# A change to a kernel

A Trainium2 kernel in raw Bass. Each change is traced through the code before it is run; then its result is given, and at the end why.

## The inputs

From the reference program:

~~~python
kernel_name = 'mk_conv_preact_d2_conv_nhwc64_e7ce08'
_drawn_inputs = setup_inputs
def setup_inputs(seed: int = 0):
    np.random.seed(seed)
    _w = jnp.asarray
    def _rec_inputs():
        import jax
        import jax.numpy as jnp
        _gk = jax.random.key(seed)
        x = -0.000125 + 0.9999 * jax.random.normal(jax.random.fold_in(_gk, 1), (8, 256, 256, 64), jnp.float32)
        return x
    x = _rec_inputs()
    def _L0_conv_setup():
        import jax, jax.numpy as jnp
        import numpy as np
        MODES = 12
        IN_C = 64
        OUT_C = 64
        key = jax.random.key(seed)
        k1, k2, k3 = jax.random.split(key, 3)
        x = jax.random.normal(k1, (8, 256, 256, IN_C), dtype=jnp.float32)
        w_real = jax.random.normal(k2, (IN_C, OUT_C, MODES, MODES), dtype=jnp.float32) * 0.01
        w_imag = jax.random.normal(k3, (IN_C, OUT_C, MODES, MODES), dtype=jnp.float32) * 0.01
        return {'x': x, 'w_real': w_real, 'w_imag': w_imag}
    _L0_conv_all = _L0_conv_setup()
    _L0_conv_in = {k: v for k, v in _L0_conv_all.items() if k in ('w_real', 'w_imag', )}
    del _L0_conv_all
    def _L1_conv_setup():
        import jax, jax.numpy as jnp
        import numpy as np
        M0F, M0B, M1 = (16, 16, 17)
        key = jax.random.key(seed)
        k1, k2, k3 = jax.random.split(key, 3)
        X = jax.random.normal(k1, (16, 128, 128, 64), dtype=jnp.float32)
        kernel_re = jax.random.uniform(k2, (32, 17, 64, 64), dtype=jnp.float32)
        kernel_im = jax.random.uniform(k3, (32, 17, 64, 64), dtype=jnp.float32)
        return {'X': X, 'kernel_re': kernel_re, 'kernel_im': kernel_im}
    _L1_conv_all = _L1_conv_setup()
    _L1_conv_in = {k: v for k, v in _L1_conv_all.items() if k in ('kernel_re', 'kernel_im', )}
    del _L1_conv_all
    return {
        "x": x,
        "L0_conv_w_real": _L0_conv_in["w_real"],
        "L0_conv_w_imag": _L0_conv_in["w_imag"],
        "L1_conv_kernel_re": _L1_conv_in["kernel_re"],
        "L1_conv_kernel_im": _L1_conv_in["kernel_im"],
    }
def setup_inputs(seed=0):
    import zlib
    import numpy as np
    out = dict(_drawn_inputs(seed))
    spreads = {}
    factors = {'L0_conv_w_real': 4.281, 'L0_conv_w_imag': 4.268}
    for name, (base, spread) in spreads.items():
        noise = np.random.default_rng([zlib.crc32(name.encode()), seed]).standard_normal(out[name].shape)
        drawn = base * np.exp(spread * noise) if base else spread * noise
        out[name] = jnp.asarray(drawn.astype(out[name].dtype))
    for name, factor in factors.items():
        out[name] = (out[name] * factor).astype(out[name].dtype)
    return out
~~~

## The kernel

This version passes the check below. Parts that the changes do not touch are left out, as marked.

~~~python
from contextlib import ExitStack
import numpy as np
import concourse.bass as bass
from concourse import mybir
F32 = mybir.dt.float32
F32R = mybir.dt.float32r
ALU = mybir.AluOpType
ACT = mybir.ActivationFunctionType
AX = mybir.AxisListType
B, H, W, C = 8, 256, 256, 64
P = 128
HT = H // P
WF, WH = 2, W // 2
M0 = 12
MR, NR = 17, 17
MX = 2 * (MR - 1)
MODES = MX * NR
NPIX = H * W
G = C // 2
EPS = 1e-5
SLOTS = 8
WS = WH // SLOTS
SLOT = HT * WF * WS * C
WT = 8
TILES = WH // WT
HB = 2 * MR
NE, NO = NR // 2 + 1, NR // 2
CG = 4
GROUPS = C // CG
BANK = 512
CHUNK = 16
CHUNKS = MODES // CHUNK
KG = CHUNK // 4
WIDE = 4
QG = 8
QGROUPS = -(-HB // QG)
PIECES = SLOTS // 2
PW = 2 * WS
ZG = BANK // (WF * PW)
ZGROUPS = C // ZG
FT = SLOTS * HT * WF * 2
PT = FT // PIECES
ZBANKS = (2, 3, 0, 1)
LOW = 64
def columns(names_widths):
    at, out = 0, {}
    for name, width in names_widths:
        out[name] = (at, width)
        at += width
    return out, at
EARLY, EARLY_W = columns([("rows", HT * WF * 2 * HB), ("even", 2 * NE), ("odd", 2 * NO), ("turn", P), ("flip", P),
                          ("flipturn", P), ("minus_j", P), ("place_re", P), ("place_im", P), ("place_conj", P),
                          ("pair", P), ("pair_top", P), ("spread", P), ("ones", 1), ("eps", 1), ("minus_n_top", 1),
                          ("two_top", 1)])
STEPS = ["group_sums", "mean0", "meansq_x", "mean0_sq", "var0", "inv0", "dc0", "staged0", "staged0_dc", "y0_a",
         "y0_b", "yh", "yh_dc", "cross", "cross_yh", "add_dc", "quad", "dquad", "add_modes", "seed_n0", "seed",
         "mean1", "var1_part", "mean1_sq", "var1", "inv1", "inv1n", "add_n0", "add_conj", "dc1"]
AFTER = {name: i + 1 for i, name in enumerate(STEPS)}
LATE, LATE_W = columns([("ident", P)])
BACK, BACK_W = columns([("rows_high", HT * P), ("rows_low", HT * P), ("cols_high", W), ("cols_low", W)])
def rounded(a):
    bits = np.asarray(a, np.float32).view(np.uint32).astype(np.uint64)
    return ((bits + 0x7FF + ((bits >> 12) & 1)) & 0xFFFFF000).astype(np.uint32).view(np.float32).astype(np.float64)
def constants():
    early, late = np.zeros((P, EARLY_W)), np.zeros((P, LATE_W))
    def put(t, where, name, value, row=0):
        a, w = where[name]
        value = value.reshape(value.shape[0], -1)
        t[row:row + value.shape[0], a:a + value.shape[1]] = value
    m, n, h = np.arange(MR), np.arange(NR), np.arange(H)
    angle = 2 * np.pi * ((h[:, None] * m[None, :]) % H) / H
    basis = np.stack([np.cos(angle), np.sin(angle)], -1)
    rows = np.zeros((P, HT, WF, 2, MR, 2))
    for ht in range(HT):
        for wf in range(WF):
            for odd in range(2):
                rows[:, ht, wf, odd] = basis[ht * P:(ht + 1) * P] * (-1 if wf and odd else 1)
    put(early, EARLY, "rows", rows)
    put(early, EARLY, "even", basis[:WH, 0::2].transpose(0, 2, 1))
    put(early, EARLY, "odd", basis[:WH, 1::2].transpose(0, 2, 1))
    eye, none = np.eye(C), np.zeros((C, C))
    blocks = {"turn": [[none, -eye], [eye, none]], "flip": [[eye, none], [none, -eye]],
              "flipturn": [[none, eye], [eye, none]], "minus_j": [[none, eye], [-eye, none]]}
    for name, b in blocks.items():
        put(early, EARLY, name, np.block(b).T)
    put(early, EARLY, "place_re", np.hstack([0.5 * eye, none]))
    put(early, EARLY, "place_im", np.hstack([none, 0.5 * eye]))
    put(early, EARLY, "place_conj", np.hstack([none, -0.5 * eye]))
    pair = np.kron(np.eye(G), np.ones((2, 2))) / (2 * NPIX)
    put(early, EARLY, "pair", np.block([[pair, pair], [pair, pair]]))
    put(early, EARLY, "pair_top", np.block([[pair, pair], [none, none]]))
    put(early, EARLY, "spread", np.tile(np.kron(np.eye(G), np.ones((1, 2))), (1, 2)) / (2 * NPIX))
    put(early, EARLY, "ones", np.ones((P, 1)))
    put(early, EARLY, "eps", np.full((P, 1), EPS))
    top = np.repeat([1.0, 0.0], C)[:, None]
    put(early, EARLY, "minus_n_top", -NPIX * top)
    put(early, EARLY, "two_top", 2 * top)
    put(late, LATE, "ident", np.eye(P))
    back = np.zeros((P, BACK_W))
    weight = np.where(n == 0, 1.0, 2.0)[:, None]
    for name, value in (("rows", basis.transpose(1, 2, 0).reshape(HB, H)),
                        ("cols", (basis.transpose(2, 1, 0) * weight).reshape(2 * NR, W))):
        high = rounded(value)
        for row in (0, LOW):
            put(back, BACK, name + "_high", high, row)
            put(back, BACK, name + "_low", rounded(value - high), row)
    return early.astype(np.float32), late.astype(np.float32), back.astype(np.float32)
def spectral_layers(nc, x, w_re, w_im, k_re, k_im, early_c, late_c, back_c, out):
    ctx = ExitStack()
    with ctx:
        def sem(name):
            return ctx.enter_context(nc.semaphore(name))
        place = [1152]
        def sb(name, width, dtype=F32, at=None):
            here = place[0] if at is None else at
            if at is None:
                place[0] += -(-width * 4 // 32) * 32
            return nc.alloc_sbuf_tensor_at(name, [P, width], dtype, offset=here)
# ... lines 119 to 129 left out
        banks = ctx.enter_context(nc.psum_tensor("banks", [P, 8, BANK], F32))
        def const(name, rows=P):
            t, where = (early, EARLY) if name in EARLY else (late, LATE)
            a, w = where[name]
            return t[0:rows, a:a + w]
        def split(name, a=0, w=None):
            at, width = BACK[name]
            return back[:, at + a:at + a + (w or width)]
        xs = ring[:, :].rearrange("p (s ht wf w c) -> p s ht wf w c", s=SLOTS, ht=HT, wf=WF, w=WS)
        xpos = ring[:, :].rearrange("p (hf pos g two) -> p hf g pos two", hf=2, g=G, two=2)
        xmv = xm[:, :].rearrange("p (m n b) -> p m n b", n=NR, b=B)
        def part(a, w, rows=P):
            return arena[0:rows, a:a + w], a + w
# ... lines 143 to 157 left out
        sumsqv = sumsq.rearrange("p (b g) -> p b g", b=B)
        L0 = M0 * M0
        w0, at0 = part(0, C * L0)
        xs0, at0x = part(at0, L0 * 2 * B)
        y0, at1 = part(at0x, L0 * 2 * B, C)
        yh, at1 = part(at1, L0 * B)
        tmp, at1 = part(at1, L0 * B)
        w0v = w0.rearrange("p (o f) -> p o f", f=L0)
        xs0v = xs0.rearrange("p (m n v b) -> p m n v b", m=M0, n=M0, v=2)
        xs0f = xs0.rearrange("p (f v b) -> p f v b", v=2, b=B)
        y0v = y0.rearrange("p (m n vb) -> p m n vb", m=M0, n=M0)
        y0f = y0.rearrange("p (f v b) -> p f v b", v=2, b=B)
        res, atr = part(0, MODES * 2 * B, C)
# ... lines 171 to 177 left out
        assert at3 <= arena.shape[1]
        rawv = raw.rearrange("p (k g ri e j) -> p k g ri e j", k=2, g=KG, ri=2, e=2)
        raw2v = raw2.rearrange("p (k g e rj) -> p k g e rj", k=2, g=KG, e=2)
        ktv = kt.rearrange("p (k f i) -> p k f i", k=2, f=CHUNK)
        xstv = xst.rearrange("p (k f v b) -> p k f v b", k=2, f=CHUNK, v=2)
# ... lines 183 to 189 left out
        def vec(i, rows=P):
            return small[0:rows, i * B:(i + 1) * B]
        gsum, mean0, mean0_sq, var0, std0, inv0, dc0, quad, dquad = (vec(i) for i in range(9))
        mean1, mean1_sq, var1, std1, inv1, inv1n, meansq_x = (vec(i) for i in range(9, 16))
        row_basis_loaded, consts_loaded, back_loaded = sem("row_basis_loaded"), sem("consts_loaded"), sem("back_loaded")
        pads_cleared = sem("pads_cleared")
# ... lines 196 to 201 left out
        w0_loaded = sem("w0_loaded")
        pe_mix, act_mix, dve_mix = sem("pe_mix"), sem("act_mix"), sem("dve_mix")
        y0_done, y0_stored = sem("y0_done"), sem("y0_stored")
        res_cleared = sem("res_cleared")
        k_loaded = [sem(f"k_loaded{i}") for i in range(2)]
        regrouped_act, regrouped_dve = sem("regrouped_act"), sem("regrouped_dve")
        kt_done, kt_act, kt_dve = sem("kt_done"), sem("kt_act"), sem("kt_dve")
        staged, turned_done, turned_stored = sem("staged"), sem("turned_done"), sem("turned_stored")
        mixed, summed = sem("mixed"), sem("summed")
# ... lines 211 to 221 left out
        def _(sp):
            a = EARLY["rows"][1]
            sp.dma_start(early[:, 0:a], early_c[:, 0:a]).then_inc(row_basis_loaded, 16)
            def load_x(b, s):
                for ht in range(HT):
                    src = x_dram[bass.ds(b, 1), s, ht].rearrange("b p wf n -> p (b wf) n")
                    sp.dma_start(xs[:, s, ht].rearrange("p wf w c -> p wf (w c)"), src).then_inc(x_loaded[s], 16)
# ... lines 229 to 246 left out
            def load_k(k, i):
                for ri in range(2):
                    src = k_dram[ri][k] if isinstance(k, int) else \
                        k_dram[ri][bass.ds(k, 1)].rearrange("k p g ej -> p (k g) ej")
                    sp.dma_start(rawv[:, i, :, ri].rearrange("p g e j -> p g (e j)"), src).then_inc(k_loaded[i], 16)
            sp.wait_ge(y0_done, 5)
            load_k(0, 0)
            load_k(1, 1)
            with sp.Fori(1, CHUNKS // 2) as kk:
                for i in range(2):
                    sp.wait_ge(regrouped_act, (kk - 1) * 2 + i + 1)
                    sp.wait_ge(regrouped_dve, (kk - 1) * 2 + i + 1)
                    load_k(2 * kk + i, i)
            def write_out(b, s, k):
                for ht in range(HT):
                    sp.wait_ge(added, k * FT + (s * HT + ht + 1) * (FT // SLOTS // HT))
                    dst = out_dram[bass.ds(b, 1), s, ht].rearrange("b p wf n -> p (b wf) n")
                    sp.dma_start(dst, xs[:, s, ht].rearrange("p wf w c -> p wf (w c)")).then_inc(stored[s], 16)
            def image(k, b, again):
                for s in range(SLOTS):
                    write_out(b, s, k)
                    if again and s >= 2:
                        sp.wait_ge(stored[s - 2], k * 32 + 32)
                        load_x(k, s - 2)
                if again:
                    for s in (SLOTS - 2, SLOTS - 1):
                        sp.wait_ge(stored[s], k * 32 + 32)
                        load_x(k, s)
            image(0, B - 1, True)
            with sp.Fori(1, B - 1) as k:
                image(k, k - 1, True)
            image(B - 1, B - 2, False)
            for s in range(SLOTS):
                sp.wait_ge(stored[s], B * 32)
        @block.tensor
        def _(pe):
            row_basis = const("rows").rearrange("p (ht wf k) -> p ht wf k", ht=HT, wf=WF)
            def row_product(b, t, i):
                ht, wf = i // WF, i % WF
                if i == 0:
                    pe.wait_ge(x_loaded[t // 2], b * 32 + 32)
                    if not (isinstance(b, int) and b == 0 and t < 4):
                        pe.wait_ge(rows_stored, b * TILES + t - 3)
                last = nc.tensor.matmul(banks[0:2 * HB, t % 4], row_basis[:, ht, wf],
                                        xs[:, t // 2, ht, wf, (t % 2) * WT:(t % 2 + 1) * WT, :],
                                        start=(i == 0), stop=(i == HT * WF - 1))
                if i == HT * WF - 1:
                    last.then_inc(rows_done, 1)
            def turn_group(b, g, first):
# ... lines 296 to 303 left out
                for j in range(CG):
                    last = nc.tensor.transpose(banks[:, 4 + g % 2, j * 2 * HB:(j + 1) * 2 * HB],
                                               rows_f[:, g * CG + j, :], const("ident")[0:2 * HB, 0:2 * HB])
                last.then_inc(turned, 1)
            def column_mode(b, i, first, wide=False):
                if i == 0:
                    pe.wait_ge(turn_stored, b * GROUPS + GROUPS)
# ... lines 311 to 320 left out
            def complex_modes(b):
                pe.wait_ge(cols_stored, b * 2 + 2)
                for minus, mats in ((0, ("ident", "turn")), (1, ("flip", "flipturn"))):
                    for q in range(2):
                        src = cols_fv[:, q, 16:0:-1, :] if minus else cols_fv[:, q, 0:16, :]
                        last = nc.tensor.matmul(banks[:, 4 + minus, 0:MODES // 2], const(mats[q]), src,
                                                start=(q == 0), stop=(q == 1))
                    last.then_inc(modes_done, 1)
# ... lines 329 to 349 left out
            with pe.Fori(2, B) as b:
                forward(b, False)
            for g in range(GROUPS):
                turn_group(B - 1, g, False)
            for i in range(2 * MR):
                column_mode(B - 1, i, False, wide=True)
            complex_modes(B - 1)
            pe.wait_ge(sumsq_done, B)
            pe.wait_ge(cols_stored, 2 * B)
            for b in range(B):
                last = nc.tensor.matmul(banks[0:G, 6, b:b + 1], sumsqv[:, b, :], const("ones"), start=True, stop=True)
            last.then_inc(pe_mix, 1)
            pe.wait_ge(modes_stored, 2 * B)
            nc.tensor.matmul(banks[:, 7, 0:B], const("pair_top"), xm[:, 0:B], start=True, stop=True)
            pe.wait_ge(dve_mix, AFTER["group_sums"])
            nc.tensor.matmul(banks[:, 7, B:2 * B], const("spread", G), gsum[0:G], start=True, stop=True
                             ).then_inc(pe_mix, 1)
            pe.wait_ge(dve_mix, AFTER["staged0_dc"])
            for t in range(3):
                nc.tensor.matmul(banks[:, t, 0:48 * B], const("minus_j"), xs0f[:, t * 48:(t + 1) * 48, 0, :],
                                 start=True, stop=True).then_inc(pe_mix, 1)
            pe.wait_ge(w0_loaded, 64)
            for t in range(5):
                f0, f1 = t * 32, min(t * 32 + 32, L0)
                pe.wait_ge(act_mix, 2 + (f1 - 1) // 48)
                for f in reversed(range(f0, f1)):
                    a = max(f0, f - WIDE + 1)
# ... lines 377 to 379 left out
            pe.wait_ge(y0_stored, 3)
            pe.wait_ge(dve_mix, AFTER["y0_b"])
            for t in range(3):
                for v, name in enumerate(("place_re", "place_im")):
                    nc.tensor.matmul(banks[:, t, 0:48 * B], const(name, C), y0f[:, t * 48:(t + 1) * 48, v, :],
                                     start=(v == 0), stop=(v == 1))
            for v, name in enumerate(("place_re", "place_conj")):
                last = nc.tensor.matmul(banks[:, 3, 0:(M0 - 1) * B], const(name, C),
                                        y0v[:, M0 - 1:0:-1, 0, v * B:(v + 1) * B], start=(v == 0), stop=(v == 1))
            last.then_inc(pe_mix, 1)
            pe.wait_ge(dve_mix, AFTER["dquad"])
            nc.tensor.matmul(banks[:, 4, 0:B], const("pair_top"), xm[:, 0:B], start=True, stop=True)
            nc.tensor.matmul(banks[:, 4, B:2 * B], const("pair"), dquad, start=True, stop=True).then_inc(pe_mix, 1)
            def prepare(k, i, reused):
                pe.wait_ge(regrouped_act, k + 1)
                pe.wait_ge(regrouped_dve, k + 1)
                if reused:
                    pe.wait_ge(kt_act, k - 1)
                    pe.wait_ge(kt_dve, k - 1)
                for e in range(2):
                    for g in range(KG):
                        last = nc.tensor.transpose(banks[:, 2 * i + e, g * P:(g + 1) * P], raw2v[:, i, g, e, :],
                                                   const("ident"))
                    last.then_inc(kt_done, 1)
                pe.wait_ge(staged, k + 1)
                if reused:
                    pe.wait_ge(turned_stored, k - 1)
                nc.tensor.matmul(banks[:, 4 + i, 0:CHUNK * B], const("minus_j"), xstv[:, i, :, 0, :],
                                 start=True, stop=True).then_inc(turned_done, 1)
            def mix(k, i, reused):
                pe.wait_ge(kt_act, k + 1)
                pe.wait_ge(kt_dve, k + 1)
                pe.wait_ge(turned_stored, k + 1)
                if reused:
                    pe.wait_ge(summed, k - 1)
                for f in reversed(range(CHUNK)):
                    a = max(0, f - WIDE + 1)
                    last = nc.tensor.matmul(banks[0:C, 6 + i, a * 2 * B:(f + 1) * 2 * B], ktv[:, i, f],
                                            xstv[:, i, a:f + 1], start=True, stop=True)
                last.then_inc(mixed, 1)
            prepare(0, 0, False)
            prepare(1, 1, False)
            mix(0, 0, False)
            prepare(2, 0, True)
            mix(1, 1, False)
            with pe.Fori(1, CHUNKS // 2 - 1) as kk:
                prepare(2 * kk + 1, 1, True)
# ... lines 427 to 431 left out
            mix(CHUNKS - 1, 1, True)
            def turn_basis(k, j, first=False):
                if j == 0:
                    pe.wait_ge(tb_ready, k + 1)
                if j >= 4:
                    pe.wait_ge(q_low, k * QGROUPS + j - 3)
                a = j * QG * 2 * NR
                last = nc.tensor.matmul(banks[:, j % 4, 0:C], early[0:C, a:a + P], const("ident")[0:C, 0:C],
                                        start=True, stop=True)
                for c in range(1, min(QG, HB - j * QG)):
                    last = nc.tensor.transpose(banks[0:2 * NR, j % 4, c * C:(c + 1) * C], tbf[:, j * QG + c, :],
                                               const("ident")[0:C, 0:C])
                last.then_inc(q_done, 1)
            def columns_group(k, n, first=False):
                j, zg = n // ZGROUPS, n % ZGROUPS
                if n == 0:
# ... lines 448 to 459 left out
                last.then_inc(z_done, 1)
            def rows_tile(k, t, first=False):
                j, s, ht, wf, wh = t // PT, t // 8, t // 4 % 2, t // 2 % 2, t % 2
                if t % PT == 0:
# ... lines 464 to 474 left out
            def inverse(k, first, more):
                for t in range(FT):
                    j, i = t // PT, t % PT
                    rows_tile(k, t, first)
                    if j + 1 < PIECES:
                        if i % 2 == 1:
                            columns_group(k, (j + 1) * ZGROUPS + i // 2, first)
                    elif more:
                        if i < QGROUPS:
                            turn_basis(k + 1, i)
                        elif PT - 1 - ZGROUPS <= i < PT - 1:
                            columns_group(k + 1, i - (PT - 1 - ZGROUPS))
# ... lines 487 to 491 left out
            with pe.Fori(1, B - 1) as k:
                inverse(k, False, True)
            inverse(B - 1, False, False)
        @block.scalar
        def _(act):
            def store_rows(b, t, reused):
                act.wait_ge(rows_done, b * TILES + t + 1)
                if reused and t == 0:
                    act.wait_ge(turned, b * GROUPS)
                nc.scalar.copy(rows_f[:, :, t * WT:(t + 1) * WT].rearrange("k c w -> k w c"),
                               banks[0:2 * HB, t % 4, :].rearrange("k (w c) -> k w c", c=C)).then_inc(rows_stored, 1)
            def store_turned(b, g, reused):
                act.wait_ge(turned, b * GROUPS + g + 1)
                if reused and g == 0:
                    act.wait_ge(cols_done, b)
                nc.scalar.copy(rows_tv[:, :, g * CG:(g + 1) * CG].rearrange("w k c -> w c k"),
                               banks[:, 4 + g % 2, 0:CG * 2 * HB].rearrange("w (c k) -> w c k", c=CG)
                               ).then_inc(turn_stored, 1)
            def store_columns(b, reused):
                act.wait_ge(cols_done, b + 1)
                if reused:
                    act.wait_ge(modes_done, 2 * b)
                for odd, n in ((0, NE), (1, NO)):
                    nc.scalar.copy(cols_fv[:, :, :, odd::2].rearrange("p q m n -> p m q n"),
                                   banks[:, 6 + odd, 0:MR * 2 * n].rearrange("p (m q n) -> p m q n", m=MR, q=2)
                                   ).then_inc(cols_stored, 1)
            def store_modes(b):
                act.wait_ge(modes_done, 2 * b + 2)
                for minus in range(2):
                    dst = xm[:, :].rearrange("p (f b) -> p f b", b=B)[:, minus * MODES // 2:(minus + 1) * MODES // 2,
                                                                     bass.ds(b, 1)]
                    nc.scalar.copy(dst, banks[:, 4 + minus, 0:MODES // 2].rearrange("p (f b) -> p f b", b=1)
                                   ).then_inc(modes_stored, 1)
            for t in range(TILES):
                store_rows(0, t, False)
            act.wait_ge(back_loaded, 16)
            nc.scalar.copy(back[:, :], back_raw).then_inc(split_ready, 1)
            def forward(b, first):
                for g in range(GROUPS):
                    store_turned(b - 1, g, not first)
                for t in range(11):
                    store_rows(b, t, True)
                store_columns(b - 1, not first)
                for t in range(11, 13):
                    store_rows(b, t, True)
                store_modes(b - 1)
                for t in range(13, TILES):
                    store_rows(b, t, True)
            forward(1, True)
            with act.Fori(2, B) as b:
                forward(b, False)
            for g in range(GROUPS):
                store_turned(B - 1, g, True)
            store_columns(B - 1, True)
            store_modes(B - 1)
            act.wait_ge(dve_mix, AFTER["var0"])
            nc.scalar.activation(std0, var0, ACT.Sqrt, bias=const("eps")).then_inc(act_mix, 1)
            for t in range(3):
                act.wait_ge(pe_mix, 3 + t)
                nc.scalar.copy(xs0f[:, t * 48:(t + 1) * 48, 1, :],
                               banks[:, t, 0:48 * B].rearrange("p (f b) -> p f b", b=B)).then_inc(act_mix, 1)
            for t, n in ((0, 32), (2, 32), (4, 16)):
                act.wait_ge(y0_done, t + 1)
                nc.scalar.copy(y0[:, t * BANK:t * BANK + n * 2 * B], banks[0:C, 3 + t, 0:n * 2 * B]
                               ).then_inc(y0_stored, 1)
            act.wait_ge(dve_mix, AFTER["var1"])
            nc.scalar.activation(std1, var1, ACT.Sqrt, bias=const("eps")).then_inc(act_mix, 1)
            def regroup(k, i, loads, reused):
                act.wait_ge(k_loaded[i], loads * 32)
                if reused:
                    act.wait_ge(kt_done, 2 * k - 2)
                nc.scalar.copy(raw2v[:, i, :, :, 0:C], rawv[:, i, :, 0]).then_inc(regrouped_act, 1)
            def prepare(k, i, reused):
                act.wait_ge(kt_done, 2 * k + 1)
                if reused:
                    act.wait_ge(mixed, k - 1)
                nc.scalar.copy(ktv[:, i, :, 0::2], banks[:, 2 * i, :].rearrange("p (f i) -> p f i", f=CHUNK)
                               ).then_inc(kt_act, 1)
                act.wait_ge(turned_done, k + 1)
                nc.scalar.copy(xstv[:, i, :, 1, :], banks[:, 4 + i, 0:CHUNK * B].rearrange("p (f b) -> p f b", b=B)
                               ).then_inc(turned_stored, 1)
            act.wait_ge(pe_mix, 6)
            act.wait_ge(dve_mix, AFTER["seed"])
            regroup(0, 0, 1, False)
            regroup(1, 1, 1, False)
            prepare(0, 0, False)
            regroup(2, 0, 2, True)
            prepare(1, 1, False)
            with act.Fori(1, CHUNKS // 2 - 1) as kk:
                regroup(2 * kk + 1, 1, kk + 1, True)
                prepare(2 * kk, 0, True)
                regroup(2 * kk + 2, 0, kk + 2, True)
                prepare(2 * kk + 1, 1, True)
            regroup(CHUNKS - 1, 1, CHUNKS // 2, True)
            prepare(CHUNKS - 2, 0, True)
            prepare(CHUNKS - 1, 1, True)
            def turned_high(k, j):
                n = min(QG, HB - j * QG)
                act.wait_ge(q_done, k * QGROUPS + j + 1)
                nc.scalar.copy(qsv[0:2 * NR, :, j * QG:j * QG + n].rearrange("nb o k -> nb k o"),
                               banks[0:2 * NR, j % 4, 0:n * C].rearrange("nb (k o) -> nb k o", o=C)
                               ).then_inc(q_high, 1)
            def columns_high(k, n):
                j, zg = n // ZGROUPS, n % ZGROUPS
                act.wait_ge(z_done, k * PIECES * ZGROUPS + n + 1)
                nc.scalar.copy(zg_view[0:HB, j % 2, zg * ZG:(zg + 1) * ZG, :],
                               banks[0:HB, ZBANKS[n % 4], :].rearrange("p (o x) -> p o x", o=ZG)).then_inc(z_high, 1)
            def inverse(k, more):
                for n in range(ZGROUPS, PIECES * ZGROUPS):
                    columns_high(k, n)
                if more:
                    for j in range(QGROUPS):
                        turned_high(k + 1, j)
                    for n in range(ZGROUPS):
                        columns_high(k + 1, n)
            act.wait_ge(pads_cleared, 1)
            for j in range(QGROUPS):
                turned_high(0, j)
            act.wait_ge(pads_cleared, 2)
            for n in range(ZGROUPS):
                columns_high(0, n)
            act.wait_ge(pads_cleared, 3)
            inverse(0, True)
            with act.Fori(1, B - 1) as k:
                inverse(k, True)
            inverse(B - 1, False)
        @block.gpsimd
        def _(pool):
            pool.wait_ge(y0_done, 5)
            nc.gpsimd.memset(res, 0.0).then_inc(res_cleared, 1)
            pool.wait_ge(staged, CHUNKS)
            nc.gpsimd.memset(qs[:, :].bitcast(F32), 0.0).then_inc(pads_cleared, 1)
            pool.wait_ge(mixed, CHUNKS)
            for j in range(2):
                half = z[:, j * WF * PW * C:(j + 1) * WF * PW * C]
                nc.gpsimd.memset(half.bitcast(F32), 0.0).then_inc(pads_cleared, 1)
        @block.vector
        def _(dve):
            def statistics(b):
                for hf in range(2):
                    for s in range(4 * hf, 4 * hf + 4):
                        dve.wait_ge(x_loaded[s], b * 32 + 32)
                    for g in range(G):
                        last = nc.vector.bn_stats(bnv[:, hf, g, :], xpos[:, hf, g])
                    last.then_inc(stats_done, TILES // 2)
                dve.wait_ge(stats_done, b * TILES + TILES)
                nc.vector.tensor_tensor(sqa.rearrange("p (x y) -> p x y", y=2), bns[:, :, :, 1], bns[:, :, :, 1],
                                        ALU.mult).then_inc(stat_step, 1)
                dve.wait_ge(stat_step, 2 * b + 1)
                nc.vector.scalar_tensor_tensor(sqb.rearrange("p (x y) -> p x y", y=2),
                                               sqa.rearrange("p (x y) -> p x y", y=2), float(SLOTS // 2 * SLOT // C),
                                               bns[:, :, :, 2], ALU.mult, ALU.add).then_inc(stat_step, 1)
                dve.wait_ge(stat_step, 2 * b + 2)
                nc.vector.tensor_reduce(sumsqv[:, bass.ds(b, 1), :].rearrange("p b g -> p (b g)"),
                                        sqb.rearrange("p (hf g eo) -> p g hf eo", hf=2, g=G), AX.XY,
                                        ALU.add).then_inc(sumsq_done, 1)
            with dve.Fori(0, B) as b:
                statistics(b)
            done = [0]
            def step(name, ins):
                done[0] += 1
                assert AFTER[name] == done[0]
                ins.then_inc(dve_mix, 1)
            def after(name):
                dve.wait_ge(dve_mix, AFTER[name])
            v = nc.vector
            dve.wait_ge(pe_mix, 1)
            step("group_sums", v.tensor_copy(gsum[0:G], banks[0:G, 6, 0:B]))
            dve.wait_ge(pe_mix, 2)
            step("mean0", v.tensor_copy(mean0, banks[:, 7, 0:B]))
            step("meansq_x", v.tensor_copy(meansq_x, banks[:, 7, B:2 * B]))
            after("meansq_x")
            step("mean0_sq", v.tensor_tensor(mean0_sq, mean0, mean0, ALU.mult))
            after("mean0_sq")
            step("var0", v.tensor_tensor(var0, meansq_x, mean0_sq, ALU.subtract))
            dve.wait_ge(act_mix, 1)
            step("inv0", v.reciprocal(inv0, std0))
            dve.wait_ge(modes_stored, 2 * B)
            step("dc0", v.scalar_tensor_tensor(dc0, mean0, const("minus_n_top"), xm[:, 0:B], ALU.mult, ALU.add))
            after("dc0")
            step("staged0", v.tensor_tensor(xs0v[:, :, :, 0, :], xmv[:, 0:M0, 0:M0, :],
                                            inv0.rearrange("p (m n b) -> p m n b", m=1, n=1
                                                           ).broadcast_to([P, M0, M0, B]), ALU.mult))
            after("staged0")
            step("staged0_dc", v.tensor_tensor(xs0[:, 0:B], dc0, inv0, ALU.mult))
            for t, name in ((1, "y0_a"), (3, "y0_b")):
                dve.wait_ge(y0_done, t + 1)
                step(name, v.tensor_copy(y0[:, t * BANK:(t + 1) * BANK], banks[0:C, 3 + t, :]))
            dve.wait_ge(pe_mix, 6)
            step("yh", v.tensor_copy(yh.rearrange("p (t f) -> p t f", t=3), banks[:, 0:3, 0:48 * B]))
            after("yh")
            step("yh_dc", v.tensor_scalar(yh[:, 0:B], banks[:, 0, 0:B], const("two_top"), None, ALU.mult))
            after("yh_dc")
            xsel = xmv[:, 0:M0, 0:M0, :].rearrange("p m n b -> p m (n b)")
            yhm = yh.rearrange("p (m nb) -> p m nb", m=M0)
            step("cross", v.scalar_tensor_tensor(tmp.rearrange("p (m nb) -> p m nb", m=M0), xsel, 2.0, yhm,
                                                 ALU.mult, ALU.add))
            after("cross")
            step("cross_yh", v.tensor_tensor(tmp, tmp, yh, ALU.mult))
            step("add_dc", v.tensor_tensor(xm[:, 0:B], xm[:, 0:B], yh[:, 0:B], ALU.add))
            after("add_dc")
            step("quad", v.tensor_reduce(quad, tmp.rearrange("p (f b) -> p b f", b=B), AX.X, ALU.add))
            after("quad")
            step("dquad", v.scalar_tensor_tensor(dquad, quad, 2.0, tmp[:, 0:B], ALU.mult, ALU.subtract))
            step("add_modes", v.tensor_tensor(xmv[:, 0:M0, 1:M0, :], xmv[:, 0:M0, 1:M0, :],
                                              yhm[:, :, B:].rearrange("p m (n b) -> p m n b", b=B), ALU.add))
            dve.wait_ge(y0_stored, 3)
            dve.wait_ge(res_cleared, 1)
            resm = res.rearrange("p (m n vb) -> p m n vb", m=MX, n=NR)
            step("seed_n0", v.tensor_scalar(resm[:, 0:M0, 0, :], y0v[:, :, 0, :], 1.0 / NPIX, None, ALU.mult))
            step("seed", v.tensor_scalar(resm[:, 0:M0, 1:M0, :], y0v[:, :, 1:M0, :], 0.5 / NPIX, None, ALU.mult))
            dve.wait_ge(pe_mix, 7)
            step("mean1", v.tensor_copy(mean1, banks[:, 4, 0:B]))
            step("var1_part", v.scalar_tensor_tensor(inv1, banks[:, 4, B:2 * B], 1.0 / NPIX, meansq_x, ALU.mult,
                                                     ALU.add))
            after("var1_part")
            step("mean1_sq", v.tensor_tensor(mean1_sq, mean1, mean1, ALU.mult))
            after("mean1_sq")
            step("var1", v.tensor_tensor(var1, inv1, mean1_sq, ALU.subtract))
            dve.wait_ge(act_mix, 5)
            step("inv1", v.reciprocal(inv1, std1))
            after("inv1")
            step("inv1n", v.tensor_scalar(inv1n, inv1, 1.0 / NPIX, None, ALU.mult))
            step("add_n0", v.tensor_tensor(xmv[:, 1:M0, 0, :], xmv[:, 1:M0, 0, :], yhm[:, 1:, 0:B], ALU.add))
            step("add_conj", v.tensor_tensor(xmv[:, MX - M0 + 1:MX, 0, :], xmv[:, MX - M0 + 1:MX, 0, :],
                                             banks[:, 3, 0:(M0 - 1) * B].rearrange("p (m b) -> p m b", b=B), ALU.add))
            step("dc1", v.scalar_tensor_tensor(xm[:, 0:B], mean1, const("minus_n_top"), xm[:, 0:B], ALU.mult,
                                               ALU.add))
            after("dc1")
            xf = xm[:, :].rearrange("p (f b) -> p f b", b=B)
            def regroup(k, i, loads, reused):
                dve.wait_ge(k_loaded[i], loads * 32)
                if reused:
                    dve.wait_ge(kt_done, 2 * k - 2)
                v.tensor_copy(raw2v[:, i, :, :, C:2 * C], rawv[:, i, :, 1]).then_inc(regrouped_dve, 1)
            def stage(k, i, reused):
                if reused:
                    dve.wait_ge(mixed, k - 1)
                v.tensor_tensor(xstv[:, i, :, 0, :], xf[:, bass.ds(k * CHUNK, CHUNK), :],
                                inv1n.rearrange("p (f b) -> p f b", f=1).broadcast_to([P, CHUNK, B]), ALU.mult
                                ).then_inc(staged, 1)
            def store_kernels(k, i):
                dve.wait_ge(kt_done, 2 * k + 2)
                v.tensor_copy(ktv[:, i, :, 1::2], banks[:, 2 * i + 1, :].rearrange("p (f i) -> p f i", f=CHUNK)
                              ).then_inc(kt_dve, 1)
            def add_up(k, i):
                dve.wait_ge(mixed, k + 1)
                dst = resf[:, bass.ds(k * CHUNK, CHUNK), :]
                v.tensor_tensor(dst, dst, banks[0:C, 6 + i, 0:CHUNK * 2 * B].rearrange("p (f vb) -> p f vb", f=CHUNK),
                                ALU.add).then_inc(summed, 1)
            regroup(0, 0, 1, False)
            regroup(1, 1, 1, False)
            stage(0, 0, False)
            store_kernels(0, 0)
            stage(1, 1, False)
            regroup(2, 0, 2, True)
            store_kernels(1, 1)
            stage(2, 0, True)
            add_up(0, 0)
            regroup(3, 1, 2, True)
            store_kernels(2, 0)
            with dve.Fori(1, CHUNKS // 2 - 1) as kk:
                stage(2 * kk + 1, 1, True)
                add_up(2 * kk - 1, 1)
                regroup(2 * kk + 2, 0, kk + 2, True)
                store_kernels(2 * kk + 1, 1)
                stage(2 * kk + 2, 0, True)
                add_up(2 * kk, 0)
                regroup(2 * kk + 3, 1, kk + 2, True)
                store_kernels(2 * kk + 2, 0)
            stage(CHUNKS - 1, 1, True)
            add_up(CHUNKS - 3, 1)
            store_kernels(CHUNKS - 1, 1)
            add_up(CHUNKS - 2, 0)
            add_up(CHUNKS - 1, 1)
            dve.wait_ge(summed, CHUNKS)
            v.memset(tb[:, 0, 1], 0.0).then_inc(tb_cleared, 1)
            dve.wait_ge(tb_cleared, 1)
            def bases(k, b):
                plus = resv[:, 1:MR - 1, :, :, bass.ds(b, 1)].rearrange("o m n v b -> o m v (n b)")
                minus = resv[:, MR:MX, :, :, bass.ds(b, 1)].rearrange("o m n v b -> o m v (n b)")
                edge = resv[:, 0:MR:MR - 1, :, :, bass.ds(b, 1)].rearrange("o m n v b -> o m v (n b)")
                inner, back = tb[:, 1:MR - 1], tb[:, MR - 2:0:-1]
                v.tensor_copy(back[:, :, 0], minus)
                v.tensor_scalar(back[:, :, 1, 0], minus[:, :, 1], -1.0, None, ALU.mult)
                v.tensor_copy(back[:, :, 1, 1], minus[:, :, 0]).then_inc(tb_minus, 1)
                v.tensor_copy(tb[:, 0:MR:MR - 1, 0], edge)
                v.tensor_scalar(tb[:, MR - 1, 1, 0], edge[:, 1, 1], -1.0, None, ALU.mult)
                v.tensor_copy(tb[:, MR - 1, 1, 1], edge[:, 1, 0])
                dve.wait_ge(tb_minus, k + 1)
                v.tensor_tensor(inner[:, :, 0], inner[:, :, 0], plus, ALU.add)
                v.tensor_tensor(inner[:, :, 1, 0], inner[:, :, 1, 0], plus[:, :, 1], ALU.add)
                v.tensor_tensor(inner[:, :, 1, 1], inner[:, :, 1, 1], plus[:, :, 0], ALU.subtract
                                ).then_inc(tb_ready, 1)
            def turned_low(k, j):
                n = min(QG, HB - j * QG)
                dve.wait_ge(q_high, k * QGROUPS + j + 1)
                part = qsv[:, :, j * QG:j * QG + n].rearrange("nb o k -> nb k o")
                v.tensor_tensor(part[LOW:LOW + 2 * NR], banks[0:2 * NR, j % 4, 0:n * C].rearrange(
                    "nb (k o) -> nb k o", o=C), part[0:2 * NR].bitcast(F32), ALU.subtract).then_inc(q_low, 1)
            def columns_low(k, n):
                j, zg = n // ZGROUPS, n % ZGROUPS
                dve.wait_ge(z_high, k * PIECES * ZGROUPS + n + 1)
                part = zg_view[:, j % 2, zg * ZG:(zg + 1) * ZG, :]
                v.tensor_tensor(part[LOW:LOW + HB], banks[0:HB, ZBANKS[n % 4], :].rearrange("p (o x) -> p o x", o=ZG),
                                part[0:HB].bitcast(F32), ALU.subtract).then_inc(z_low, 1)
            def add_field(k, t):
                s, ht, wf, wh = t // 8, t // 4 % 2, t // 2 % 2, t % 2
                if t % 8 == 0:
                    dve.wait_ge(x_loaded[s], k * 32 + B * 32)
                dve.wait_ge(field_done, k * FT + t + 1)
                dst = xs[:, s, ht, wf, wh * WT:(wh + 1) * WT, :]
                v.tensor_tensor(dst, dst, banks[:, 4 + t % 4, :].rearrange("p (w c) -> p w c", c=C), ALU.add
                                ).then_inc(added, 1)
            def image(k, more):
# ... lines 807 to 828 left out
            with dve.Fori(1, B - 1) as k:
                image(k, True)
            image(B - 1, False)
_INS = ["x", "L0_conv_w_real", "L0_conv_w_imag", "L1_conv_kernel_re", "L1_conv_kernel_im"]
def kernel(**inputs):
# ... lines 834 to 836 left out
    from concourse.bass_utils import run_bass_kernel_spmd as _run
    nc = _bacc.Bacc("TRN2", target_bir_lowering=False, num_devices=1, dynamic_dma_scratch_size=1024)
    early_c, late_c, back_c = constants()
    arrays = {name: _np.ascontiguousarray(inputs[name]) for name in _INS}
    arrays["early_c"], arrays["late_c"], arrays["back_c"] = early_c, late_c, back_c
    args = [nc.dram_tensor(f"in_{n}", a.shape, _mybir.dt.from_np(a.dtype), kind="ExternalInput").ap()
            for n, a in arrays.items()]
    out = nc.dram_tensor("out_0", (B, H, W, C), _mybir.dt.float32, kind="ExternalOutput").ap()
# ... lines 845 to 848 left out
~~~

## The check

Each version is built for the chip and then run in the instruction-level simulator with its race detector on. The run must end, and the outputs must be finite and agree with the reference within bounds. A version can fail by a data race, a semaphore race, a deadlock, NaN or inf, wrong values, a read of memory that it has not written, or a refusal by the build. The simulator fills memory that was never written with NaN and refuses most reads of bytes that still belong to an earlier tile.

## Change 1, to the kernel above

~~~diff
--- before.py
+++ after.py
@@ -53,8 +53,8 @@
                           ("pair", P), ("pair_top", P), ("spread", P), ("ones", 1), ("eps", 1), ("minus_n_top", 1),
                           ("two_top", 1)])
 STEPS = ["group_sums", "mean0", "meansq_x", "mean0_sq", "var0", "inv0", "dc0", "staged0", "staged0_dc", "y0_a",
-         "y0_b", "yh", "yh_dc", "cross", "cross_yh", "add_dc", "quad", "dquad", "add_modes", "seed_n0", "seed",
-         "mean1", "var1_part", "mean1_sq", "var1", "inv1", "inv1n", "add_n0", "add_conj", "dc1"]
+         "y0_b", "yh", "yh_dc", "cross", "cross_yh", "add_dc", "quad", "dquad", "seed_n0", "seed", "mean1",
+         "var1_part", "mean1_sq", "var1", "add_modes", "inv1", "inv1n", "add_n0", "add_conj", "dc1"]
 AFTER = {name: i + 1 for i, name in enumerate(STEPS)}
 LATE, LATE_W = columns([("ident", P)])
 BACK, BACK_W = columns([("rows_high", HT * P), ("rows_low", HT * P), ("cols_high", W), ("cols_low", W)])
@@ -554,8 +554,6 @@
                 act.wait_ge(y0_done, t + 1)
                 nc.scalar.copy(y0[:, t * BANK:t * BANK + n * 2 * B], banks[0:C, 3 + t, 0:n * 2 * B]
                                ).then_inc(y0_stored, 1)
-            act.wait_ge(dve_mix, AFTER["var1"])
-            nc.scalar.activation(std1, var1, ACT.Sqrt, bias=const("eps")).then_inc(act_mix, 1)
             def regroup(k, i, loads, reused):
                 act.wait_ge(k_loaded[i], loads * 32)
                 if reused:
@@ -573,7 +571,10 @@
             act.wait_ge(pe_mix, 6)
             act.wait_ge(dve_mix, AFTER["seed"])
             regroup(0, 0, 1, False)
+            act.wait_ge(dve_mix, AFTER["var1"])
+            nc.scalar.activation(std1, var1, ACT.Sqrt, bias=const("eps")).then_inc(act_mix, 1)
             regroup(1, 1, 1, False)
+            act.wait_ge(dve_mix, AFTER["add_n0"])
             prepare(0, 0, False)
             regroup(2, 0, 2, True)
             prepare(1, 1, False)
@@ -655,6 +656,11 @@
             def after(name):
                 dve.wait_ge(dve_mix, AFTER[name])
             v = nc.vector
+            def regroup(k, i, loads, reused):
+                dve.wait_ge(k_loaded[i], loads * 32)
+                if reused:
+                    dve.wait_ge(kt_done, 2 * k - 2)
+                v.tensor_copy(raw2v[:, i, :, :, C:2 * C], rawv[:, i, :, 1]).then_inc(regrouped_dve, 1)
             dve.wait_ge(pe_mix, 1)
             step("group_sums", v.tensor_copy(gsum[0:G], banks[0:G, 6, 0:B]))
             dve.wait_ge(pe_mix, 2)
@@ -693,13 +699,13 @@
             step("quad", v.tensor_reduce(quad, tmp.rearrange("p (f b) -> p b f", b=B), AX.X, ALU.add))
             after("quad")
             step("dquad", v.scalar_tensor_tensor(dquad, quad, 2.0, tmp[:, 0:B], ALU.mult, ALU.subtract))
-            step("add_modes", v.tensor_tensor(xmv[:, 0:M0, 1:M0, :], xmv[:, 0:M0, 1:M0, :],
-                                              yhm[:, :, B:].rearrange("p m (n b) -> p m n b", b=B), ALU.add))
             dve.wait_ge(y0_stored, 3)
             dve.wait_ge(res_cleared, 1)
             resm = res.rearrange("p (m n vb) -> p m n vb", m=MX, n=NR)
             step("seed_n0", v.tensor_scalar(resm[:, 0:M0, 0, :], y0v[:, :, 0, :], 1.0 / NPIX, None, ALU.mult))
             step("seed", v.tensor_scalar(resm[:, 0:M0, 1:M0, :], y0v[:, :, 1:M0, :], 0.5 / NPIX, None, ALU.mult))
+            after("seed")
+            regroup(0, 0, 1, False)
             dve.wait_ge(pe_mix, 7)
             step("mean1", v.tensor_copy(mean1, banks[:, 4, 0:B]))
             step("var1_part", v.scalar_tensor_tensor(inv1, banks[:, 4, B:2 * B], 1.0 / NPIX, meansq_x, ALU.mult,
@@ -708,6 +714,9 @@
             step("mean1_sq", v.tensor_tensor(mean1_sq, mean1, mean1, ALU.mult))
             after("mean1_sq")
             step("var1", v.tensor_tensor(var1, inv1, mean1_sq, ALU.subtract))
+            regroup(1, 1, 1, False)
+            step("add_modes", v.tensor_tensor(xmv[:, 0:M0, 1:M0, :], xmv[:, 0:M0, 1:M0, :],
+                                              yhm[:, :, B:].rearrange("p m (n b) -> p m n b", b=B), ALU.add))
             dve.wait_ge(act_mix, 5)
             step("inv1", v.reciprocal(inv1, std1))
             after("inv1")
@@ -719,11 +728,6 @@
                                                ALU.add))
             after("dc1")
             xf = xm[:, :].rearrange("p (f b) -> p f b", b=B)
-            def regroup(k, i, loads, reused):
-                dve.wait_ge(k_loaded[i], loads * 32)
-                if reused:
-                    dve.wait_ge(kt_done, 2 * k - 2)
-                v.tensor_copy(raw2v[:, i, :, :, C:2 * C], rawv[:, i, :, 1]).then_inc(regrouped_dve, 1)
             def stage(k, i, reused):
                 if reused:
                     dve.wait_ge(mixed, k - 1)
@@ -739,8 +743,6 @@
                 dst = resf[:, bass.ds(k * CHUNK, CHUNK), :]
                 v.tensor_tensor(dst, dst, banks[0:C, 6 + i, 0:CHUNK * 2 * B].rearrange("p (f vb) -> p f vb", f=CHUNK),
                                 ALU.add).then_inc(summed, 1)
-            regroup(0, 0, 1, False)
-            regroup(1, 1, 1, False)
             stage(0, 0, False)
             store_kernels(0, 0)
             stage(1, 1, False)
~~~

### Trace

1. Hunks in order.
   - `STEPS`: `add_modes` moves from before `seed_n0` to after `var1`, which changes `dve_mix` targets.
   - ScalarE: the `std1` Sqrt moves between `regroup(0, 0, 1, False)` and `regroup(1, 1, 1, False)` (`act_mix`). A new wait on `AFTER["add_n0"]` precedes `prepare(0, 0, False)`, which writes `kt` and `xst`.
   - VectorE: `regroup` is defined earlier. Trip 0 runs after `seed`, trip 1 after `var1`, then `add_modes`. The old definition and the two old calls go (`raw2`, `regrouped_dve`, `k_loaded`).

2. Does the step counter still match? The new list gives dquad 18, seed_n0 19, seed 20, mean1 21, var1_part 22, mean1_sq 23, var1 24, add_modes 25, inv1 26, inv1n 27, add_n0 28, add_conj 29, dc1 30. The emitted calls come in that order, and `regroup` does not call `step`. So `assert AFTER[name] == done[0]` holds. `v` is bound just above the moved definition.

3. Can the engines now wait in a circle? SP loads trips 0 and 1 after `y0_done` 5, two DMAs each, so `k_loaded[i]` reaches 32 with no dependence on regrouping. VectorE passes seed (20), then regroup 0. PE reaches `pe_mix` 7 after dquad (18), so mean1 to var1 (24) run. ScalarE has passed seed and regroup 0, sees 24 and issues `std1`. `act_mix` is 1 + 3 + 1 = 5, which releases `inv1`. VectorE reaches 28, and ScalarE enters `prepare(0)`. `std1` stands before ScalarE's `regroup(1)`, so no link points backward.

4. Does the early VectorE write of `raw2` hit live layer-0 data? Known offsets in words: w0 0–9216, xs0 to 11520, y0 to 13824, yh to 14976, tmp to 16128; `res` is 0–8704. Lines 171 to 177, which place `raw`, `raw2`, `kt` and `xst`, are left out, so each buffer has to be checked by its readers.
   - y0: last VectorE reads are the two seeds, closed by `after("seed")`. PE's reads end at `pe_mix` 6, awaited before `yh`.
   - tmp: last reads are quad and dquad, below 20.
   - xs0 and w0: reads end at `y0_done` 5 and the earlier `pe_mix` values.
   - yh: still read by add_modes (25) and add_n0 (28).

5. Could `raw2` lie on yh? In the version before the change ScalarE wrote `raw2v[:, i, :, :, 0:C]` after only var1, with add_n0 still ahead and unordered against it. Those writes cover half of every 128 words, and add_n0 reads 8 words every 96 across yh. A broad overlap would have raced in a version that passes. Packing after `res` in the printed view order would give `raw` 8704–10752, `raw2` to 12800, `kt` to 14848: `raw2` then ends before yh, and `kt` touches it. The placement is not printed, so this remains an inference.

6. `kt` on yh is the sharper question. `prepare(0)` on ScalarE used to sit behind `regrouped_dve`, hence behind dc1; that order is lost. The replacement `act.wait_ge(dve_mix, AFTER["add_n0"])` needs 28, past the last yh reader. VectorE's own `store_kernels` and `stage` still follow `after("dc1")`. ScalarE's `xst` write needs `turned_done`, hence `staged` 1, hence dc1.

7. PSUM is now entered sooner. PE `prepare(0, 0)` transposes into banks 0 and 1 once both regroup counts reach 1. Their last readers, `yh` (12) and `yh_dc` (13), completed before VectorE passed 20 and issued regroup 0. Bank 3 is read late by `add_conj`; PE writes banks 2 and 3 only in `prepare(1, 1)`, behind `pe.wait_ge(staged, k + 1)` of trip 0. Stage 0 follows dc1 (30), so bank 3 is free. Bank 4 (`mean1`, `var1_part`) is rewritten behind the same wait. The PSUM page's bank-collision warning is therefore met.

8. `add_modes` moved past PE's read of `xm[:, 0:B]`; it touches only n = 1 to 11, disjoint words. `cross` read the old `xm`, and `after("cross")` completed earlier. `stage` reads all of `xm` after 30.

9. Reload of `raw`: `load_k(2, 0)` waits for both regroup counts at 1, `load_k(3, 1)` for 2. The middle trips are unchanged, and the last still waits `CHUNKS // 2 * 32`. Both readers of `k_loaded[0]` at 32 finish before further increments are issued. `kt_done` and `regrouped_dve` keep one writer engine each.

10. Forecast: a pass. The riskiest new access is ScalarE's first `kt` write while yh is live, closed by the wait on `AFTER["add_n0"]`. The remaining doubt is the unprinted arena placement of `raw2`.

Verdict before the run: it passes the check (chance of passing: 88 in 100).

### Result

The version passed the check.

## Why change 1 passed

A near version failed with a data race:

~~~text
RaceCondition: Single-core race (core 0)
WRITE(arena_52) without proper synchronization with prior op READ(arena_52) which is DVE instruction #563, but this WRITE is only synchronized with DVE instructions through #561.
Prior Instruction I-5147 : DVE TensorTensor out=[dt.float32@xm_50_set+8:[[4352, 128], [136, 12], [1, 88]]] in=[dt.float32@xm_50_set+8:[[4352, 128], [136, 12], [1, 88]], dt.float32@arena_52_set+13832:[[16896, 128], [96, 12], [1, 88]]] op=AluOpType.add  update:S[dve_mix]++1
Current Instruction I-4587 : ACT TensorCopy wait:S[kt_done]>=1 out=[dt.float32@arena_52_set+13568:[[16896, 128], [2, 512]]] in=[dt.float32@banks_set:[[4096, 128], [1, 512]]]  update:S[kt_act]++1
~~~

From that version to this one:

~~~diff
--- before.py
+++ after.py
@@ -575,4 +575,5 @@
             nc.scalar.activation(std1, var1, ACT.Sqrt, bias=const("eps")).then_inc(act_mix, 1)
             regroup(1, 1, 1, False)
+            act.wait_ge(dve_mix, AFTER["add_n0"])
             prepare(0, 0, False)
             regroup(2, 0, 2, True)
~~~

The place most likely to break is ScalarE's first write of `kt` over `yh`. In the kernel before the change VectorE called `regroup(0, 0, 1, False)` only after `after("dc1")`. PE's transposes wait for `regrouped_dve`, so `kt_done`, and with it ScalarE's copy into `ktv`, came after every read of `yh`. The change moves that regroup to just after `seed`, while `add_modes` (25) and `add_n0` (28) still have to read `yh`. That old order is gone.

`act.wait_ge(dve_mix, AFTER["add_n0"])` restores it, because a count of 28 includes both reads. The near version differs by that line alone. Its message names the VectorE add reading `arena_52` from 13832, which is `yh` (13824) plus 8, so `add_modes`. It also names the ScalarE write from 13568 in steps of 2 for 512 elements, ending at 14590, with `kt_done` at 1: the first `kt` copy. The copy was ordered only through VectorE #561, likely `var1`, while the read is #563.

The deciding rule, from code and message: the writer must wait, directly or through a chain of other engines' waits, for a count that includes the last read. VectorE's own `stage` and `store_kernels` still follow `after("dc1")`.

On a chip. No chip run of this version is shown, and a pass in the simulator leaves that open.

The trace in hindsight. The forecast was right, and step 6 decided it: it named the lost order through `regrouped_dve`, the writer, and the wait for 28 that replaces it.

Step 5's layout is false, for one at "`kt` to 14848", from 12800. The message starts `kt` at 13568; with 2 × 16 × 64 = 2048 words it ends at 15616, over `yh` from its first word and into `tmp`. The step called this an inference from left-out lines.

Its open doubt about `raw2` largely closes: the printed row is 16896 words, so only 1280 remain above `kt`. A disjoint 2048-word `raw2` in the arena must lie below 13568, clear of `yh`. The run shows no race there. The step counts, the offsets in step 4 and `act_mix` 5 recount correctly.

To carry over. When work is hoisted ahead of a chain of steps, list what its semaphore used to order on other engines, and check that each write to a buffer reusing the chain's memory waits, directly or through other engines, for a count that includes the last read.
